# A change to a kernel

A Trainium2 kernel in raw Bass. Each change is traced through the code before it is run; then its result is given, and at the end why.

## The inputs

From the reference program:

~~~python
kernel_name = 'mk_early_fusion_d2_tok_img1024_r4_685913'
~~~

The reference program's inputs, by name, type and shape:

~~~text
x: float32 [16, 3, 96, 96]
txt: float32 [16, 128, 256]
L0_tok_cls_token: float32 [1, 1, 256]
L0_tok_cls_pos_embedding: float32 [1, 1, 256]
L0_tok_ln1_g: float32 [768]
L0_tok_ln1_b: float32 [768]
L0_tok_W: float32 [768, 256]
L0_tok_bias: float32 [256]
L0_tok_ln2_g: float32 [256]
L0_tok_ln2_b: float32 [256]
L0_attn_W_in: float32 [256, 560]
L0_attn_b_in: float32 [560]
L0_attn_A_log: float32 [16]
L0_attn_W_out: float32 [256, 256]
L0_attn_b_out: float32 [256]
L0_ffn_macro_w: float32 [256, 4]
L0_ffn_micro_w: float32 [4, 256, 2]
L0_ffn_gate_w: float32 [8, 256, 512]
L0_ffn_up_w: float32 [8, 256, 512]
L0_ffn_down_w: float32 [8, 512, 256]
L1_attn_Wq: float32 [256, 256]
L1_attn_bq: float32 [256]
L1_attn_Wk: float32 [256, 256]
L1_attn_bk: float32 [256]
L1_attn_Wv: float32 [256, 256]
L1_attn_bv: float32 [256]
L1_attn_Wf: float32 [256, 256]
L1_attn_bf: float32 [256]
L1_ffn_w1: float32 [4, 256, 1024]
L1_ffn_b1: float32 [4, 1024]
L1_ffn_w2: float32 [4, 1024, 256]
L1_ffn_b2: float32 [4, 256]
L1_ffn_wr: float32 [256, 4]
L1_ffn_br: float32 [4]
~~~

## The kernel

This version passes the check below. Parts that the changes do not touch are left out, as marked.

~~~python
from contextlib import ExitStack
import numpy as np
import concourse.bass as bass
from concourse import mybir
F32 = mybir.dt.float32
BF16 = mybir.dt.bfloat16
F16 = mybir.dt.float16
I32 = mybir.dt.int32
U32 = mybir.dt.uint32
ALU = mybir.AluOpType
ACT = mybir.ActivationFunctionType
AX = mybir.AxisListType.X
AXS = [mybir.AxisListType.X, mybir.AxisListType.XY]
P = 128
BATCH, TEXT, D = 16, 128, 256
GRID, PATCH, CH = 6, 16, 3
IMG = GRID * GRID + 1
SEQ = IMG + TEXT
PDIM = PATCH * PATCH * CH
PC = PDIM // P
KC = D // P
PER = 3
IT = -(-BATCH // PER)
IROWS = PER * IMG
IPAD = 112
LAST = BATCH - PER * (IT - 1)
NT = BATCH + IT
# ... lines 28 to 31 left out
EPS = 1e-5
G0, E0, F0 = 4, 2, 512
SLOT0 = (BATCH * SEQ + G0 * (P - 1)) // P
W0N = 2 * KC * F0 + (F0 // P) * D
E1, F1, TOPK = 4, 1024, 2
# ... lines 37 to 40 left out
W1N = KC * F1 + (F1 // P) * D
W1W = E1 * W1N
# ... lines 43 to 51 stand in the diff
NCOL = 22
NWS = KC * (96 + D + D + 12)
XW0 = G0 * E0 * W0N
SCALE = float(D) ** -0.5
NATT = 4 * KC * D + 3 * SEQ + P + SEQ
NSM1 = 4 * KC + (F1 // P) * E1 + E1
# ... lines 58 to 60 left out
AHEAD = 2
SAT = 17.0
def ceil_even(n):
    return n + n % 2
class Region:
    def __init__(self, t, words, at=0):
        self.t, self.words, self.at = t, words, at
    def take(self, shape, dt=F32):
        n = int(np.prod(shape))
        words = n if dt not in (BF16, F16) else ceil_even(n) // 2
        assert self.at + words <= self.words, (self.at, words, self.words)
        ap = self.t[:, self.at:self.at + words]
        self.at += ceil_even(words)
        if dt != F32:
            ap = ap.bitcast(dt)
        if len(shape) == 1:
            return ap
        names = "abcdef"[:len(shape)]
        kw = {c: s for c, s in zip(names[1:], shape[1:])}
        return ap.rearrange(f"p ({' '.join(names)}) -> p {' '.join(names)}", **kw)
class Chain:
    def __init__(self, eng, sem):
        self.eng, self.sem, self.n, self.loop = eng, sem, 0, None
    def link(self, ins):
        ins.then_inc(self.sem, 1)
        if self.loop is None:
            self.n += 1
            self.eng.wait_ge(self.sem, self.n)
        else:
            self.loop[1] += 1
            self.eng.wait_ge(self.sem, self.loop[0] * self.loop[2] + (self.n + self.loop[1]))
    def begin(self, i, per):
        self.loop = [i, 0, per]
    def end(self, trips):
# ... lines 95 to 123 left out
def known(i, value):
    return isinstance(i, int) and i == value
# ... lines 126 to 135 left out
def build(nc, txt, patches, wtok, cols, rows_a, consts, pe_table, wsmall, w0, wattn, rows_f, w1, wsmall1,
          b2rows, out):
    with ExitStack() as ctx:
        def sb(name, shape, dt=F32):
            return ctx.enter_context(nc.sbuf_tensor(name, shape, dt))
        def sem(name):
            return ctx.enter_context(nc.semaphore(name))
        h = sb("h", [P, NT, D])
        XW, YW = G0 * E0 * W0N, 16900
        X = sb("X", [P, XW])
        Y = sb("Y", [P, YW])
# ... lines 147 to 149 left out
        wsm = sb("wsm", [P, NWS])
# ... lines 151 to 153 left out
        stats = sb("stats", [P, NT, 2, 6])
        mv = sb("mv", [P, NT, 2])
        rs4 = sb("rs4", [P, 4, NT])
        var, std, rstd, newt = (rs4[:, i, :] for i in range(4))
# ... lines 158 to 172 left out
        tok = stats.rearrange("p t a b -> p (t a b)")[:, 0:3 * SLOT1].rearrange("p (i s) -> p i s", i=3)
        slote = sb("slote", [P, SLOT1], I32)
# ... lines 175 to 181 stand in the diff
        dest = sb("dest", [P, SLOT1], U32)
        k_ident = cst[:, 0:P]
        k_upper = cst[:, P:2 * P]
        at = 2 * P
# ... lines 186 to 188 left out
        k_slot = cst[:, at:at + SLOT1]; at += SLOT1
# ... lines 190 to 200 left out
        wr0 = rw.take([KC, 12])
# ... lines 202 to 213 left out
        pay = Region(Y, YW, pay_at).take([NT, PAY0])
        pT = ry.take([2, PC, IPAD])
        xn = ry.take([2, D])
        x2T = xn.rearrange("p a (k r) -> p a k r", k=KC)
        gT = ry.take([2, KC, P])
        petab = gT.rearrange("p a k n -> p (a k n)")[:, 0:D]
        rd = Region(Y, YW)
        xin = rd.take([2, PAY0])
        ybuf = rd.take([2, D])
# ... lines 223 to 227 left out
        hTh = rd.take([2, 4, P], F16)
        hTl = rd.take([2, 4, P], F16)
# ... lines 230 to 256 stand in the diff
        qT, kT = qkT[:, :, 0], qkT[:, :, 1]
        tcos = rx.take([2, KC, SEQ])
# ... lines 259 to 264 left out
        oTi = rx.take([KC, PB * IMG])
        nmax, smax, psum_, rsum = (rx.take([2]) for _ in range(4))
# ... lines 267 to 287 stand in the diff
        patches_loaded = sem("patches_loaded")
# ... lines 289 to 293 left out
        var_ready = sem("var_ready")
        std_ready = sem("std_ready")
# ... lines 296 to 304 left out
        xn_ready = sem("xn_ready")
        xn_tr = sem("xn_tr")
# ... lines 307 to 319 left out
        hb_added = sem("hb_added")
# ... lines 321 to 324 left out
        x2_copied = sem("x2_copied")
        stats_ready = sem("stats_ready")
# ... lines 327 to 344 left out
        y_done = sem("y_done")
        y_copied = sem("y_copied")
        y_out = [sem("y_out0"), sem("y_out1")]
        hot_ready = sem("hot_ready")
        map_psum = sem("map_psum")
# ... lines 350 to 357 stand in the diff
        amax_row = sem("amax_row")
        amax_psum = sem("amax_psum")
        scale_ready = sem("scale_ready")
        attn_loaded = sem("attn_loaded")
        xTi_copied = sem("xTi_copied")
# ... lines 363 to 365 left out
        k_psum = sem("k_psum")
        v_psum = sem("v_psum")
# ... lines 368 to 379 left out
        bf_added = sem("bf_added")
        h3_added = sem("h3_added")
# ... lines 382 to 388 stand in the diff
        biased = sem("biased")
# ... lines 390 to 401 left out
        y1_out = [sem(f"y1_out{i}") for i in range(4)]
# ... lines 403 to 406 left out
        def store_out(sp):
            sp.dma_start(out[:, IMG:SEQ, :].rearrange("b s d -> b (s d)"),
                         sum1[0:BATCH * P].rearrange("(b s) d -> b (s d)", s=P)).then_inc(out_written, 16)
# ... lines 410 to 432 stand in the diff
                if t:
                    product(t - 1, (t - 1) % 2)
            product(NT - 1, (NT - 1) % 2)
# ... lines 436 to 441 left out
        def pe_slots(pe, done, n, tiles, inrow, intile):
# ... lines 443 to 447 left out
            ins.then_inc(map_psum, 1)
        def dve_norm(dve, pay_):
            def norm(t, slot, j):
                nc.vector.tensor_scalar(pay_[:, bass.ds(t, 1), 0:D], h[:, bass.ds(t, 1), :], mv[:, bass.ds(t, 1), 0],
                                        rstd[:, bass.ds(t, 1)], ALU.subtract, ALU.mult).then_inc(xn_ready, 1)
            pipelined(dve, NT, norm)
        def moments_of_all(dve, chain, layer):
            dve.wait_ge(stats_ready, layer * NT)
            for t in range(NT):
                ins = nc.vector.bn_aggr(mv[:, t, :], stats[:, t, 0, :])
            chain.link(ins)
        def over(ap, n):
            return ap.unsqueeze(1).broadcast_to([P, n, NT])
        def first_max(chain, values, top, hot):
            chain.link(nc.vector.tensor_reduce(top, values.rearrange("p g t -> p t g"), AX, ALU.max))
            chain.link(nc.vector.tensor_tensor(hot, values, over(top, 4), ALU.is_equal))
            taken = newt
            chain.link(nc.vector.tensor_copy(taken, hot[:, 0, :]))
            for g in range(1, 4):
                chain.link(nc.vector.tensor_tensor(hot[:, g, :], hot[:, g, :], taken, ALU.is_gt))
# ... lines 468 to 478 stand in the diff
            chain.link(nc.vector.tensor_tensor(to, spare[:, 0:tiles], to, ALU.subtract))
            chain.link(nc.vector.tensor_tensor(to, to, from_, ALU.add))
        def positions(dve, chain, choices, tiles, done, inrow, intile, unit):
# ... lines 482 to 537 left out
            dve.wait_ge(map_psum, done + 1)
            tile_, row_, taken = (PS[:, 7, i * tiles:(i + 1) * tiles] for i in range(3))
            place, from_, to = (tok[:, i, 0:tiles] for i in range(3))
# ... lines 541 to 543 left out
            chain.link(nc.vector.tensor_scalar(from_, place, float(TOKENS), -float(TOKENS), ALU.is_ge, ALU.mult))
# ... lines 545 to 554 stand in the diff
                                               apply_absolute_value=True))
# ... lines 556 to 570 left out
        def pe_scale(pe, layer):
            pe.wait_ge(amax_ready, layer + 1)
            nc.tensor.transpose(PS[0:1, 3, 0:P], amax[:, 0:1], k_ident).then_inc(amax_psum, 1)
            pe.wait_ge(amax_row, layer + 1)
            nc.tensor.matmul(PS[:, 3, 256:257], onesf[0:1, :], amax[0:1, 1:2], start=True, stop=True).then_inc(amax_psum, 1)
# ... lines 576 to 586 stand in the diff
                         for w_ in (w_hi, w_lo))
        def pe_experts0(pe):
# ... lines 589 to 610 left out
            def product_out(i, s, w_):
# ... lines 612 to 619 left out
                if s == 1:
                    ins.then_inc(y_done, 1)
# ... lines 622 to 681 left out
        def dve_experts0(dve):
# ... lines 683 to 696 left out
            def split_h(i, s):
                dve.wait_ge(hT_hi, 2 * i + s + 1)
                nc.vector.scalar_tensor_tensor(out=hTl[:, s, :, :].rearrange("p c r -> p (c r)"), in0=PS[:, 4 + s, 0:F0],
                                               scalar=hscale[:, 0:1], in1=hTh[:, s, :, :].rearrange("p c r -> p (c r)"),
                                               op0=ALU.mult, op1=ALU.subtract).then_inc(hT_lo, 1)
# ... lines 702 to 719 left out
        def pool_slots0(pool):
            pool.wait_ge(rows_stored, 16)
            pool.wait_ge(source_ready, 1)
            pool.wait_ge(dest_ready, 1)
            def gather(n):
# ... lines 725 to 727 left out
                nc.gpsimd.indirect_dma_start(
# ... lines 729 to 738 stand in the diff
# ... lines 739 to 826 left out
        def dve_experts1(dve):
# ... lines 828 to 838 left out
            def split_h(i, s):
# ... lines 840 to 846 left out
                nc.vector.scalar_tensor_tensor(out=lo_, in0=act_, scalar=hscale[:, 2:3], in1=hi_, op0=ALU.mult,
                                               op1=ALU.subtract).then_inc(h1_lo, 1)
# ... lines 849 to 867 left out
        def pool_slots1(pool):
            pool.wait_ge(rows_stored, 32)
            pool.wait_ge(source_ready, 2)
            pool.wait_ge(dest_ready, 2)
            def gather(n):
# ... lines 873 to 875 left out
                nc.gpsimd.indirect_dma_start(
                    out=x1in[:, n // 2 % 2, n % 2, :], out_offset=None, in_=xs1,
                    in_offset=bass.IndirectOffsetOnAxis(ap=source[:, n:n + 1], axis=0)).then_inc(x1_in[n // 2 % 2], 16)
# ... lines 879 to 902 stand in the diff
            act_experts0(act)
# ... lines 904 to 910 stand in the diff
            pe.wait_ge(stage_free, AHEAD + XW // CW)
# ... lines 912 to 915 left out
# ... lines 916 to 926 stand in the diff
            moments_of_all(dve, chain, 1)
            inverse_roots()
            dve_norm(dve, pay)
            dve.wait_ge(stage_free, AHEAD + XW // CW)
# ... lines 931 to 955 left out
            for e in range(E0):
                chain.link(nc.vector.tensor_tensor(pay[:, :, D + e], u[:, e, :], a, ALU.mult))
# ... lines 958 to 986 stand in the diff
                    sp.dma_start(stage[:, k, :], w1[:, bass.ds((2 * n + k) * CW, CW)]).then_inc(stage_full[k], 16)
        def heads(eng, body):
            body(0, 0)
            body(1, 1)
            with eng.Fori(1, BATCH // 2 - 1) as j:
                body(2 * j, 0)
                body(2 * j + 1, 1)
# ... lines 994 to 1012 stand in the diff
                ins.then_inc(xn_tr, 1)
            def project(b, slot):
# ... lines 1015 to 1027 left out
                ins.then_inc(v_psum, 1)
            def scores(b, slot):
# ... lines 1030 to 1033 left out
                                               start=(m == 0), stop=(m == KC - 1))
                ins.then_inc(s_psum, 1)
            def transpose_p(b, slot):
                pe.wait_ge(p_normed, b + 1)
                nc.tensor.transpose(PS[:, 4, 0:P], pA, k_ident)
                nc.tensor.transpose(PS[:, 4, P:SEQ], pB[0:SEQ - P, 0:P], k_ident[0:SEQ - P, 0:SEQ - P])
                nc.tensor.transpose(PS[0:SEQ - P, 4, SEQ:2 * SEQ - P], pB[0:SEQ - P, P:SEQ],
                                    k_ident[0:SEQ - P, 0:SEQ - P]).then_inc(pt_psum, 1)
            def values(b, slot):
# ... lines 1043 to 1048 left out
                                           pT2[0:SEQ - P, :], start=False, stop=True)
# ... lines 1050 to 1064 stand in the diff
                if not known(b, 0):
# ... lines 1066 to 1071 left out
            for n in range(IT):
# ... lines 1073 to 1075 left out
                for m in range(KC):
                    ins = nc.tensor.matmul(PS[0:r, 6 - n, 0:D], oTi[:, m, n * IROWS:n * IROWS + r], wf[:, m, :],
# ... lines 1078 to 1091 stand in the diff
                act.wait_ge(s_max, b + 1)
# ... lines 1093 to 1099 left out
            def copy_ot(b):
                act.wait_ge(ot_psum, b + 1)
                o_ = PS[:, 5, 0:KC * SEQ].rearrange("p (k r) -> p k r", k=KC)
                nc.scalar.activation(oTb, o_[:, :, IMG:SEQ], ACT.Copy).then_inc(ot_copied, 1)
                nc.scalar.activation(oTi[:, :, bass.ds(b * IMG, IMG)], o_[:, :, 0:IMG], ACT.Copy).then_inc(ot_copied, 1)
# ... lines 1105 to 1117 stand in the diff
                chunk(b, slot, j)
# ... lines 1119 to 1123 left out
            run(BATCH - 2, 0, BATCH // 2 - 1)
# ... lines 1125 to 1155 stand in the diff
                if b < BATCH - 2:
                    image(b + 2)
# ... lines 1158 to 1173 stand in the diff
                    for m in range(KC):
                        nc.vector.scalar_tensor_tensor(out=tcos[:, i, m, :], in0=PS[:, bank, m * SEQ:(m + 1) * SEQ],
                                                       scalar=bias[:, m:m + 1], in1=k_cos, op0=ALU.add, op1=ALU.mult)
                        ins = nc.vector.scalar_tensor_tensor(
                            out=tsin[:, i, m, :], in0=PS[:, bank, (1 - m) * SEQ:(2 - m) * SEQ],
                            scalar=bias[:, 1 - m:2 - m], in1=k_sin if m else k_nsin, op0=ALU.add, op1=ALU.mult)
                    ins.then_inc(rope_mul, 1)
            def copy_v(b, slot):
                dve.wait_ge(v_psum, b + 1)
# ... lines 1183 to 1193 left out
            def normalise_p(b):
                dve.wait_ge(p_exp, b + 1)
                chain.link(nc.vector.reciprocal(rsum, psum_))
                nc.vector.tensor_scalar(pA, pA, rsum[:, 0:1], None, ALU.mult)
# ... lines 1198 to 1204 stand in the diff
                dve.wait_ge(h3_added, b + 1)
                nc.vector.bn_stats(stats[:, bass.ds(b, 1), 0, :], hb).then_inc(stats_ready, 1)
            chain.link(nc.vector.memset(smax[:, :], 0.0))
            chain.link(nc.vector.memset(psum_[:, :], 1.0))
# ... lines 1209 to 1223 stand in the diff
                if not known(b, 0):
# ... lines 1225 to 1233 left out
            batch(BATCH - 1, 1)
# ... lines 1235 to 1240 stand in the diff
                dve.wait_ge(h3_added, BATCH + n + 1)
                nc.vector.bn_stats(stats[:, BATCH + n, 0, :], h[:, BATCH + n, :]).then_inc(stats_ready, 1)
        def sp_layer1(sp):
            sp.wait_ge(h3_added, NT)
            sp.dma_start(sum1[0:TOKENS].rearrange("(t p) n -> p t n", p=P), h[:, :, :]).then_inc(sum_based, 16)
            store_rows(sp, xs1, pay1, 2)
# ... lines 1247 to 1254 stand in the diff
            for i, bank in enumerate(C_BANKS):
                nc.scalar.activation(rest1[:, 2 * i:2 * i + 2, :], PS[:, bank, :].rearrange("p (e n) -> p e n", e=2),
                                     ACT.Copy).then_inc(c_copied, 1)
# ... lines 1258 to 1264 stand in the diff
                    for c in range(F1 // P):
                        off = e * W1N + KC * F1 + c * D
# ... lines 1267 to 1271 left out
                ins.then_inc(c_psum, 1)
# ... lines 1273 to 1279 stand in the diff
            pe_slots(pe, 1, TOPK * NT, SLOT1, inrow1, intile1)
            pe.wait_ge(slots_ready, 2)
            pe.wait_ge(dest_ready, 2)
            pe_experts1(pe)
# ... lines 1284 to 1289 stand in the diff
                chain.link(nc.gpsimd.tensor_tensor(csum, csum, rest1[:, e, :], ALU.add))
            chain.link(nc.gpsimd.tensor_tensor(rest1, b2all, rest1, ALU.subtract))
# ... lines 1292 to 1298 stand in the diff
                chain.link(nc.vector.tensor_reduce(amax[:, 3:4], c_b1c, AX, ALU.max, apply_absolute_value=True))
                chain.link(nc.vector.scalar_tensor_tensor(out=a_, in0=a_, scalar=float(D), in1=amax[:, 3:4],
                                                          op0=ALU.mult, op1=ALU.add))
            dve.wait_ge(stage_free, AHEAD + XW // CW + W1W // CW)
# ... lines 1303 to 1306 left out
            nc.vector.tensor_tensor(lg, PS[:, 6, 0:4 * NT].rearrange("p (t g) -> p g t", g=4),
                                    c_br.unsqueeze(2).broadcast_to([P, 4, NT]), ALU.add).then_inc(logits_ready, 1)
# ... lines 1309 to 1313 left out
            nc.vector.tensor_tensor(rb[:, 1, :], v2, v1, ALU.subtract).then_inc(logits_ready, 1)
# ... lines 1315 to 1328 left out
        def _(sp):
# ... lines 1330 to 1337 left out
            with sp.Fori(0, XW // CW // 2) as n:
                for k in range(2):
                    sp.wait_ge(stage_free, 2 * n + (k + 1))
                    sp.dma_start(stage[:, k, :], w0[:, bass.ds((2 * n + k) * CW, CW)]).then_inc(stage_full[k], 16)
            sp_rest(sp)
            store_out(sp)
        def split_chunks(pool, hi, lo, words, first):
            for n in range(first, first + words // CW):
                cols_ = slice((n - first) * CW, (n - first + 1) * CW)
                if first == 0 and n == XNT_CHUNK:
                    pool.wait_ge(xn_tr, AHEAD + BATCH)
# ... lines 1349 to 1357 left out
        def _(pool):
# ... lines 1359 to 1366 left out
            nc.gpsimd.tensor_scalar(spare[:, :], k_slot, float(P), float(TOKENS), ALU.mult, ALU.add).then_inc(spare_ready, 1)
# ... lines 1368 to 1371 left out
        @block.scalar
# ... lines 1373 to 1381 stand in the diff
            act.wait_ge(small_loaded, 16 * NSMALL)
# ... lines 1383 to 1396 left out
            act.sem_inc(xT_copied, AHEAD)
            def copy_xT(t, rows, slot):
                act.wait_ge(xn_tr, t + 1 + AHEAD)
# ... lines 1400 to 1445 left out
        def _(pe):
# ... lines 1447 to 1495 left out
            def scan_sum():
                pe.wait_ge(sc_ready, 2)
                for t in range(NT):
# ... lines 1499 to 1501 left out
                    rows_ = P if t < BATCH else nb * IMG
# ... lines 1503 to 1540 left out
        @block.vector
# ... lines 1542 to 1556 stand in the diff
                for half in range(2):
                    ins = nc.vector.bn_stats(stats[0:IPAD, BATCH + j, half, :], pt[0:IPAD, j, half * 384:(half + 1) * 384])
# ... lines 1559 to 1563 left out
            for j in range(IT):
                nc.vector.tensor_scalar(pt[0:IPAD, j, :], pt[0:IPAD, j, :], mv[0:IPAD, BATCH + j, 0:1],
                                        rstd[0:IPAD, BATCH + j:BATCH + j + 1],
                                        ALU.subtract, ALU.mult).then_inc(patch_normed, 1)
# ... lines 1568 to 1611 left out
            image = h[0:IPAD, BATCH:NT, :]
# ... lines 1613 to 1624 left out
            def norm(t, rows, slot):
                dve.wait_ge(xn_tr, t + 1)
                nc.vector.tensor_scalar(xn[:, slot, :], h[:, bass.ds(t, 1), :], mv[:, bass.ds(t, 1), 0],
                                        rstd[:, bass.ds(t, 1)], ALU.subtract, ALU.mult).then_inc(xn_ready, 1)
# ... lines 1629 to 1649 left out
            for t in range(NT):
                g = (t if t < BATCH else (t - BATCH) * PER) // SB
                rows_ = P if t < BATCH else IROWS if t < NT - 1 else LAST * IMG
# ... lines 1653 to 1678 left out
def shape_constants():
# ... lines 1680 to 1682 left out
    at = 2 * P
# ... lines 1684 to 1689 left out
    c[:, at:at + 4 * NFULL] = np.tile(np.arange(NFULL) * P, 4); at += 4 * NFULL
# ... lines 1691 to 1708 left out
def lay_out(i):
# ... lines 1710 to 1734 left out
    wattn = np.concatenate([chunks(w, KC).reshape(P, -1) for w in (
# ... lines 1736 to 1739 left out
    small1 = np.zeros((P, NSM1), np.float32)
    at = 4 * KC
# ... lines 1742 to 1767 left out
~~~

## The check

Each version is built for the chip and then run in the instruction-level simulator with its race detector on. The run must end, and the outputs must be finite and agree with the reference within bounds. A version can fail by a data race, a semaphore race, a deadlock, NaN or inf, wrong values, a read of memory that it has not written, or a refusal by the build. The simulator fills memory that was never written with NaN and refuses most reads of bytes that still belong to an earlier tile. The race detector takes semaphore waits and drains, with what follows from them, as order. Queue order serves between TensorE's matmuls and transposes, except in the row-tile case below; on another engine it does not order a compute instruction's write after an earlier compute instruction's read, whatever the distance. It also counts as data races, when nothing orders them, two engines on one PSUM bank and 32-partition quadrant, reads included; two matmuls from different row tiles of one tiling mode into one bank and quadrant; and two Pool instructions in which different Q7 cores both read or both write the same 16 partitions, the cores being counted from each operand's start partition. A wait on an engine's compute instruction covers its earlier compute instructions. Most reads of SBUF or PSUM bytes last written under another tensor's name are refused, padding included.

## Change 1, to the kernel above

~~~diff
--- before.py
+++ after.py
@@ -43,9 +43,7 @@
 PAY0 = D + E0
 PAY1 = D + E1
 TOKENS = NT * P
-DUMP = 2 * TOKENS
-RUNS = [(0, 6, P), (6, 6, P), (12, 4, P), (BATCH, IT - 1, IROWS), (NT - 1, 1, LAST * IMG)]
-BACK_DVE, BACK_POOL = (0, 2), (1, 3, 4)
+BACK = (((BATCH, 1), (0, 4)), ((BATCH + 1, IT - 1),), ((4, BATCH - 4),))
 CW = 1024
 NFULL = -(-BATCH * SEQ // P)
 NCST = 3 * P + NT + 4 * NT + 4 * NFULL + SLOT1 + NT + TOPK * NT + 3
@@ -175,7 +173,7 @@
         spare = sb("spare", [P, SLOT1])
         PS = ctx.enter_context(nc.psum_tensor("PS", [P, 8, 512], F32))
         xs0 = nc.dram_tensor("xs0", [TOKENS, PAY0], F32).ap()
-        ys0 = nc.dram_tensor("ys0", [DUMP + SLOT0, D], F32).ap()
+        sum0 = nc.dram_tensor("sum0", [TOKENS + SLOT0 * P, D], F32).ap()
         xs1 = nc.dram_tensor("xs1", [TOKENS, PAY1], F32).ap()
         sum1 = nc.dram_tensor("sum1", [TOKENS + SLOT1 * P, D], F32).ap()
         source = sb("source", [P, SLOT1], U32)
@@ -230,27 +228,32 @@
         hots0 = Region(Y, YW, rd.at)
         inrow0, intile0 = hots0.take([NT, P], BF16), hots0.take([NT, 3, SLOT0], BF16)
         assert hots0.at <= pay_at
-        back = rd.take([NT, D])
+        assert rd.at <= NT * PAY1
+        ra1 = Region(Y, YW)
+        pay1 = ra1.take([NT, PAY1])
+        wattn_sb = ra1.take([NATT])
+        wq, wk, wv, wf = (wattn_sb[:, i * KC * D:(i + 1) * KC * D].rearrange("p (k n) -> p k n", k=KC) for i in range(4))
+        tab = wattn_sb[:, 4 * KC * D:NATT]
+        k_cos, k_sin, k_nsin = (tab[:, i * SEQ:(i + 1) * SEQ] for i in range(3))
+        k_maskA, k_maskB = tab[:, 3 * SEQ:3 * SEQ + P], tab[:, 3 * SEQ + P:4 * SEQ + P]
+        w1l = ra1.take([W1W], F16)
         xnt = X[:, XW - BATCH * D:XW].rearrange("p (t n) -> p t n", t=BATCH)
         XNT_CHUNK = (XW - BATCH * D - XW // 2) // (CW // 2)
-        end = Region(X, XW, XW - (NSM1 + 2 * (F1 // P) * E1 + 2 * E1 * D))
-        small1 = end.take([NSM1])
+        rl = Region(wsm, NWS)
+        rowsF = rl.take([2, D])
+        small1 = rl.take([NSM1])
         wr1 = small1[:, 0:4 * KC].rearrange("p (k e) -> p k e", k=KC)
         c_b1c = small1[:, 4 * KC:4 * KC + (F1 // P) * E1]
         c_br = small1[:, NSM1 - E1:NSM1]
-        gb1 = end.take([(F1 // P) * E1])
-        gbh, gbl = end.take([(F1 // P) * E1], F16), end.take([(F1 // P) * E1], F16)
+        gb1 = rl.take([(F1 // P) * E1])
+        gbh, gbl = rl.take([(F1 // P) * E1], F16), rl.take([(F1 // P) * E1], F16)
+        XE = XW - W1W // 2 - 2 * E1 * D
+        end = Region(X, XW, XE)
+        w1h = end.take([W1W], F16)
         b2all = end.take([E1, D])
         rest1 = end.take([E1, D])
-        XE = XW - (NSM1 + 2 * (F1 // P) * E1 + 2 * E1 * D)
         rx = Region(X, XE)
-        wq, wk, wv, wf = (rx.take([KC, D]) for _ in range(4))
-        tab = X[:, 4 * KC * D:NATT]
-        k_cos, k_sin, k_nsin = (tab[:, i * SEQ:(i + 1) * SEQ] for i in range(3))
-        k_maskA, k_maskB = tab[:, 3 * SEQ:3 * SEQ + P], tab[:, 3 * SEQ + P:4 * SEQ + P]
-        rx.at = ceil_even(NATT)
-        rowsF = rx.take([2, D])
-        xnF = rx.take([2, D])
+        xnF = rx.take([IT + 2, D])
         xTi = rx.take([KC, PB * IMG])
         xTb = rx.take([2, KC, SEQ])
         qkT = rx.take([2, 2, KC, SEQ])
@@ -267,21 +270,16 @@
         rg = Region(X, XE)
         early = Region(X, XE, rg.at)
         inrow1, intile1 = early.take([TOPK * NT, P], BF16), early.take([TOPK * NT, 3, SLOT1], BF16)
-        back1 = rg.take([NT, D])
         hh1 = rg.take([2, 4, T1])
-        assert early.at <= rg.at
-        pay1 = rg.take([NT, PAY1])
-        back0 = pay1.rearrange("p t n -> p (t n)")[:, 0:NT * D].rearrange("p (t n) -> p t n", t=NT)
         wall1 = rg.take([SLOT1])
         bias1 = rg.take([2, F1 // P])
-        x2G = rg.take([2, KC, P])
         x1in = rg.take([2, 2, PAY1])
         y1buf = rg.take([2, 2, D])
         x1h, x1l = rg.take([2, KC, T1], F16), rg.take([2, KC, T1], F16)
         h1Th, h1Tl = rg.take([2, 4, T1], F16), rg.take([2, 4, T1], F16)
+        assert early.at <= rg.at
+        x2G = rg.take([2, KC, P])
         csum = rg.take([D])
-        w1h = Y[:, 0:W1W // 2].bitcast(F16)
-        w1l = Y[:, W1W // 2:W1W].bitcast(F16)
         w0h = X[:, 0:XW // 2].bitcast(F16)
         w0l = X[:, XW // 2:XW].bitcast(F16)
         text_loaded = sem("text_loaded")
@@ -350,8 +348,13 @@
         source_ready = sem("source_ready")
         dest_ready = sem("dest_ready")
         rows_stored = sem("rows_stored")
-        taken_back = [sem(f"taken_back{i}") for i in range(len(RUNS))]
-        added_back = sem("added_back")
+        sum0_based = sem("sum0_based")
+        back_stats = sem("back_stats")
+        xi_ready = sem("xi_ready")
+        xi_tr = sem("xi_tr")
+        bi_added = sem("bi_added")
+        b2_loaded = sem("b2_loaded")
+        h_loaded = [sem(f"h_loaded{i}") for i in range(len(BACK))]
         out_written = sem("out_written")
         slots_ready = sem("slots_ready")
         amax_ready = sem("amax_ready")
@@ -382,7 +385,6 @@
         small1_loaded = sem("small1_loaded")
         rest_ready = sem("rest_ready")
         c_copied = sem("c_copied")
-        added_pool = sem("added_pool")
         gb_ready = sem("gb_ready")
         gb_split = sem("gb_split")
         c_psum = sem("c_psum")
@@ -410,23 +412,25 @@
             image = sum1[BATCH * P:TOKENS].rearrange("(j r) d -> j r d", r=P)
             for i in range(PER):
                 n = len(range(i, BATCH, PER))
-                sp.dma_start(out[i:BATCH:PER, 0:IMG, :], image[0:n, i * IMG:(i + 1) * IMG, :]).then_inc(out_written, 16)
+                sp.dma_start(out[i:BATCH:PER, 0:IMG, :].rearrange("b s d -> b (s d)").rearrange("b (q e) -> q b e", q=16),
+                             image[0:n, i * IMG:(i + 1) * IMG, :].rearrange("b s d -> b (s d)")
+                             .rearrange("b (q e) -> q b e", q=16)).then_inc(out_written, 16)
             sp.wait_ge(out_written, 16 * (1 + PER))
         def act_dispatch(act, before, x2T_, bank0):
             def copies(t, slot, j):
-                act.wait_ge(xn_tr, before[0] * NT + AHEAD + t + 1)
+                act.wait_ge(xn_tr, before[0] + AHEAD + t + 1)
                 nc.scalar.activation(x2T_[:, slot, :, :], PS[:, bank0 + slot, 0:KC * P].rearrange("p (k r) -> p k r", k=KC),
                                      ACT.Copy).then_inc(x2_copied, 1)
             pipelined(act, NT, copies)
         def pe_route(pe, before, x2T_, pay_, weights, n, bank0):
             def product(t, slot):
-                pe.wait_ge(x2_copied, before[1] * NT + t + 1)
+                pe.wait_ge(x2_copied, before[1] + t + 1)
                 for k in range(KC):
                     ins = nc.tensor.matmul(PS[:, 6, bass.ds(t * n, n)], x2T_[:, slot, k, :], weights[:, k, :],
                                            start=(k == 0), stop=(k == KC - 1))
                 ins.then_inc(route_psum, 1)
             for t in range(NT):
-                pe.wait_ge(xn_ready, before[0] * NT + t + 1)
+                pe.wait_ge(xn_ready, before[0] + t + 1)
                 for k in range(KC):
                     ins = nc.tensor.transpose(PS[:, bank0 + t % 2, k * P:(k + 1) * P], pay_[:, t, k * P:(k + 1) * P], k_ident)
                 ins.then_inc(xn_tr, 1)
@@ -468,11 +472,6 @@
                 chain.link(nc.vector.tensor_tensor(taken, taken, hot[:, g, :], ALU.max))
         def sum_over(chain, out_, values):
             chain.link(nc.vector.tensor_reduce(out_, values.rearrange("p g t -> p t g"), AX, ALU.add))
-        def dest_of_choice(dve, chain, tiles, from_, to, taken, place):
-            chain.link(nc.vector.tensor_scalar(from_, k_slot[:, 0:tiles], float(DUMP), None, ALU.add))
-            chain.link(nc.vector.tensor_tensor(to, from_, taken, ALU.mult))
-            chain.link(nc.vector.tensor_tensor(to, from_, to, ALU.subtract))
-            chain.link(nc.vector.tensor_tensor(to, to, place, ALU.add))
         def dest_of_token(dve, chain, tiles, from_, to, taken):
             dve.wait_ge(spare_ready, 2)
             chain.link(nc.vector.tensor_tensor(to, spare[:, 0:tiles], taken, ALU.mult))
@@ -545,10 +544,7 @@
             chain.link(nc.vector.tensor_tensor(from_, from_, place, ALU.add))
             nc.vector.tensor_copy(source[:, 0:tiles], from_).then_inc(source_ready, 1)
             dve.wait_ge(source_ready, done + 1)
-            if choices == 1:
-                dest_of_choice(dve, chain, tiles, from_, to, taken, place)
-            else:
-                dest_of_token(dve, chain, tiles, from_, to, taken)
+            dest_of_token(dve, chain, tiles, from_, to, taken)
             nc.vector.tensor_copy(dest[:, 0:tiles], to).then_inc(dest_ready, 1)
         def dve_bound(dve, chain, weights, bound):
             chain.link(nc.vector.tensor_reduce(amax[:, 0:1], weights, AXS[len(weights.shape) - 2], ALU.max,
@@ -576,11 +572,6 @@
         def store_rows(sp, rows_, pay_, n):
             sp.wait_ge(pay_ready, n)
             sp.dma_start(rows_.rearrange("(t p) n -> p t n", p=P), pay_).then_inc(rows_stored, 16)
-        def take_back(sp, results, choice, buffer, k):
-            tile0, n, r = RUNS[k]
-            rows_ = results[choice * TOKENS + tile0 * P:choice * TOKENS + (tile0 + n) * P, :]
-            sp.dma_start(buffer[0:r, tile0:tile0 + n, :], rows_.rearrange("(t p) n -> p t n", p=P)[0:r, :, :])\
-                .then_inc(taken_back[k], 16)
         def expert_weights(pe, w_hi, w_lo, words, i, experts):
             e = pe.value_load(slote[0:1, bass.ds(i, 1)], min_val=0, max_val=experts - 1)
             return tuple(w_.rearrange("p (e n) -> p e n", n=words)[:, bass.ds(e, 1), :].rearrange("p e n -> p (e n)")
@@ -729,10 +720,12 @@
                     out=xin[:, n % 2, :], out_offset=None, in_=xs0,
                     in_offset=bass.IndirectOffsetOnAxis(ap=source[:, n:n + 1], axis=0)).then_inc(x_in[n % 2], 16)
             def send(i):
+                if i == 0:
+                    pool.wait_ge(sum0_based, 16)
                 pool.wait_ge(y_copied, i + 1)
                 nc.gpsimd.indirect_dma_start(
-                    out=ys0, out_offset=bass.IndirectOffsetOnAxis(ap=dest[:, i:i + 1], axis=0),
-                    in_=ybuf[:, i % 2, :], in_offset=None).then_inc(y_out[i % 2], 16)
+                    out=sum0, out_offset=bass.IndirectOffsetOnAxis(ap=dest[:, i:i + 1], axis=0),
+                    in_=ybuf[:, i % 2, :], in_offset=None, compute_op=ALU.add).then_inc(y_out[i % 2], 16)
             pool_slots(pool, SLOT0, 3, gather, send)
         def pe_experts1(pe):
             def transpose_x(i, slot, j):
@@ -879,24 +872,35 @@
             def send(i):
                 if i == 0:
                     pool.wait_ge(sum_based, 16)
-                else:
-                    pool.wait_ge(y1_out[(i - 1) % 4], 16 * ((i - 1) // 4 + 1))
+                elif i % 2 == 0:
+                    for before in (i - 2, i - 1):
+                        pool.wait_ge(y1_out[before % 4], 16 * (before // 4 + 1))
                 pool.wait_ge(y1_copied, i + 1)
                 nc.gpsimd.indirect_dma_start(
                     out=sum1, out_offset=bass.IndirectOffsetOnAxis(ap=dest[:, i:i + 1], axis=0),
                     in_=y1buf[:, i // 2 % 2, i % 2, :], in_offset=None, compute_op=ALU.add).then_inc(y1_out[i % 4], 16)
             pool_slots(pool, SLOT1, 8, gather, send)
         def sp_rest(sp):
+            sp.wait_ge(hb_added, NT)
+            sp.dma_start(sum0[0:TOKENS].rearrange("(t p) n -> p t n", p=P), h[:, :, :]).then_inc(sum0_based, 16)
             store_rows(sp, xs0, pay, 1)
+            sp.wait_ge(rows_stored, 16)
+            sp.wait_ge(map_psum, 1)
+            sp.wait_ge(y_done, 2)
+            sp.dma_start(wattn_sb, wattn).then_inc(attn_loaded, 16)
+            sp.dma_start(rowsF.rearrange("p a n -> p (a n)"), rows_f.broadcast_to([P, 2 * D])).then_inc(attn_loaded, 16)
+            sp.dma_start(small1, wsmall1).then_inc(small1_loaded, 16)
             for k in range(2):
                 sp.wait_ge(y_out[k], 16 * ((SLOT0 + 1 - k) // 2))
-            for k in range(len(RUNS)):
-                take_back(sp, ys0, 0, back, k)
+            for k, parts in enumerate(BACK):
+                for t, n in parts:
+                    sp.dma_start(h[:, t:t + n, :], sum0[t * P:(t + n) * P].rearrange("(t p) n -> p t n", p=P))\
+                        .then_inc(h_loaded[k], 16)
             sp_attention(sp)
             sp_layer1(sp)
         def act_rest(act, roots):
             roots(5)
-            act_dispatch(act, (1, 0), x2T, 0)
+            act_dispatch(act, (NT, 0), x2T, 0)
             act.wait_ge(logits_ready, 1)
             nc.scalar.activation(rb[:, :, :], ra[:, :, :], ACT.Sigmoid).then_inc(sig_ready, 1)
             act.wait_ge(scale_ready, 1)
@@ -904,7 +908,7 @@
             act_attention(act, roots)
             act_layer1(act, roots)
         def pe_rest(pe):
-            pe_route(pe, (1, 0), x2T, pay, wr0, 12, 0)
+            pe_route(pe, (NT, 0), x2T, pay, wr0, 12, 0)
             pe_scale(pe, 0)
             pe_count(pe, 0)
             pe_slots(pe, 0, NT, SLOT0, inrow0, intile0)
@@ -916,11 +920,6 @@
             pe_layer1(pe)
         def pool_rest(pool):
             pool_slots0(pool)
-            for k in BACK_POOL:
-                t, n, r = RUNS[k]
-                pool.wait_ge(taken_back[k], 16)
-                nc.gpsimd.tensor_tensor(h[0:r, t:t + n, :], h[0:r, t:t + n, :], back[0:r, t:t + n, :], ALU.add)\
-                    .then_inc(added_pool, 1)
             pool_attention(pool)
             pool_layer1(pool)
         def dve_rest(dve, chain, inverse_roots):
@@ -958,29 +957,13 @@
             dve.sem_inc(pay_ready, 1)
             positions(dve, chain, 1, SLOT0, 0, inrow0, intile0, 1)
             dve_experts0(dve)
-            for k in BACK_DVE + BACK_POOL:
-                t, n, r = RUNS[k]
-                if k in BACK_DVE:
-                    dve.wait_ge(taken_back[k], 16)
-                    nc.vector.tensor_tensor(h[0:r, t:t + n, :], h[0:r, t:t + n, :], back[0:r, t:t + n, :], ALU.add)\
-                        .then_inc(added_back, 1)
-                    dve.wait_ge(added_back, BACK_DVE.index(k) + 1)
-                else:
-                    dve.wait_ge(added_pool, BACK_POOL.index(k) + 1)
-                for i in range(t, t + n):
-                    nc.vector.bn_stats(stats[:, i, 0, :], h[:, i, :]).then_inc(stats_ready, 1)
             dve_attention(dve, chain, inverse_roots)
             dve_layer1(dve, chain, inverse_roots)
         NF = 2 * NT
         def sp_attention(sp):
-            sp.wait_ge(y_done, SLOT0)
-            sp.dma_start(X[:, 0:NATT], wattn).then_inc(attn_loaded, 16)
-            sp.dma_start(rowsF.rearrange("p a n -> p (a n)"), rows_f.broadcast_to([P, 2 * D])).then_inc(attn_loaded, 16)
-            sp.dma_start(small1, wsmall1).then_inc(small1_loaded, 16)
-            sp.dma_start(b2all.rearrange("p a n -> p (a n)"), b2rows.broadcast_to([P, E1 * D])).then_inc(small1_loaded, 16)
+            sp.wait_ge(h_loaded[2], 16)
+            sp.dma_start(b2all.rearrange("p a n -> p (a n)"), b2rows.broadcast_to([P, E1 * D])).then_inc(b2_loaded, 16)
             first = XW // CW
-            sp.wait_ge(added_back, len(BACK_DVE))
-            sp.wait_ge(added_pool, len(BACK_POOL))
             with sp.Fori(0, W1W // CW // 2) as n:
                 for k in range(2):
                     sp.wait_ge(stage_free, first + 2 * n + (k + 1))
@@ -994,19 +977,17 @@
             body(BATCH - 2, 0)
             body(BATCH - 1, 1)
         def pe_attention(pe):
-            pe.wait_ge(attn_loaded, 32)
-            for n in range(IT):
-                pe.wait_ge(xn_ready, NF + n + 1)
-                if n:
-                    pe.wait_ge(xTi_copied, n)
+            def image(n):
+                pe.wait_ge(xi_ready, n + 1)
+                if n >= 3:
+                    pe.wait_ge(xTi_copied, n - 1)
                 for k in range(KC):
-                    ins = nc.tensor.transpose(PS[:, 7, k * P:(k + 1) * P], xnF[:, n % 2, k * P:(k + 1) * P], k_ident)
-                ins.then_inc(xn_tr, 1)
+                    ins = nc.tensor.transpose(PS[:, 6, n % 2 * D + k * P:n % 2 * D + (k + 1) * P],
+                                              xnF[:, 2 + n, k * P:(k + 1) * P], k_ident)
+                ins.then_inc(xi_tr, 1)
             def text(b, slot):
-                pe.wait_ge(xn_ready, NF + IT + b + 1)
-                if known(b, 0):
-                    pe.wait_ge(xTi_copied, IT)
-                else:
+                pe.wait_ge(xn_ready, NF + b + 1)
+                if not known(b, 0):
                     pe.wait_ge(xTb_copied, b)
                 for k in range(KC):
                     ins = nc.tensor.transpose(PS[:, 7, k * P:(k + 1) * P], xnF[:, slot, k * P:(k + 1) * P], k_ident)
@@ -1050,15 +1031,22 @@
                 ins.then_inc(ot_psum, 1)
             def out_text(b, slot):
                 pe.wait_ge(ot_copied, 2 * b + 2)
+                if known(b, 0):
+                    pe.wait_ge(xTi_copied, IT)
                 wait_from(pe, h3_added, b)
                 for m in range(KC):
                     ins = nc.tensor.matmul(PS[:, 6, 0:D], oTb[:, m, :], wf[:, m, :], start=(m == 0), stop=(m == KC - 1))
                 ins.then_inc(pr_psum, 1)
+            image(0)
             text(0, 0)
             text(1, 1)
+            pe.wait_ge(attn_loaded, 32)
             project(0, 0)
             def batch(b, slot):
                 scores(b, slot)
+                if known(b, 0):
+                    for n in range(1, IT):
+                        image(n)
                 if not known(b, BATCH - 1):
                     project(b + 1, 1 - slot)
                 transpose_p(b, slot)
@@ -1078,14 +1066,15 @@
                                            start=(m == 0), stop=(m == KC - 1))
                 ins.then_inc(pr_psum, 1)
         def act_attention(act, roots):
-            roots(6)
-            for n in range(IT):
-                act.wait_ge(xn_tr, AHEAD + NF + n + 1)
+            act.wait_ge(small1_loaded, 16)
+            nc.scalar.activation(gb1, c_b1c, ACT.Gelu).then_inc(gb_ready, 1)
+            def image(n):
+                act.wait_ge(xi_tr, n + 1)
                 nc.scalar.activation(xTi[:, :, n * IROWS:(n + 1) * IROWS],
-                                     PS[:, 7, 0:KC * P].rearrange("p (k r) -> p k r", k=KC)[:, :, 0:IROWS],
+                                     PS[:, 6, n % 2 * D:(n % 2 + 1) * D].rearrange("p (k r) -> p k r", k=KC)[:, :, 0:IROWS],
                                      ACT.Copy).then_inc(xTi_copied, 1)
             def text(b, slot):
-                act.wait_ge(xn_tr, AHEAD + NF + IT + b + 1)
+                act.wait_ge(xn_tr, AHEAD + NF + b + 1)
                 nc.scalar.activation(xTb[:, slot, :, IMG:SEQ], PS[:, 7, 0:KC * P].rearrange("p (k r) -> p k r", k=KC),
                                      ACT.Copy).then_inc(xTb_copied, 1)
             def exps(b):
@@ -1105,13 +1094,18 @@
             def chunk(n, k, j):
                 act.wait_ge(stage_full[k], 16 * (XW // CW // 2 + j + 1))
                 nc.scalar.activation(w1h[:, bass.ds(n * CW, CW)], stage[:, k, :], ACT.Copy).then_inc(w_high, 1)
-            act.wait_ge(small1_loaded, 32)
-            nc.scalar.activation(gb1, c_b1c, ACT.Gelu).then_inc(gb_ready, 1)
+            roots(6, 0, BATCH + 1)
+            image(0)
             text(0, 0)
             text(1, 1)
+            roots(7, BATCH + 1, IT - 1)
+            for n in range(1, IT):
+                image(n)
             def run(b, slot, j):
                 exps(b)
                 copy_pt(b)
+                if known(b, 1):
+                    roots(8, 4, BATCH - 4)
                 if not (isinstance(b, int) and b >= BATCH - 2):
                     text(b + 2, slot)
                 copy_ot(b)
@@ -1125,31 +1119,36 @@
             run(BATCH - 1, 1, BATCH // 2 - 1)
         def pool_attention(pool):
             pool.wait_ge(attn_loaded, 32)
-            pool.wait_ge(xTi_copied, IT)
             def image(b):
-                pool.wait_ge(xn_tr, AHEAD + NF + IT + b + 1)
+                if b % PER == 0:
+                    pool.wait_ge(xTi_copied, b // PER + 1)
+                if b >= 2:
+                    pool.wait_ge(k_psum, b - 1)
+                    pool.wait_ge(v_psum, b - 1)
                 nc.gpsimd.tensor_copy(xTb[:, b % 2, :, 0:IMG], xTi[:, :, b * IMG:(b + 1) * IMG]).then_inc(xTb_image, 1)
             def rope(b):
                 for i in range(2):
                     pool.wait_ge(rope_mul, 2 * b + i + 1)
                     nc.gpsimd.tensor_tensor(qkT[:, b % 2, i], tcos[:, i], tsin[:, i], ALU.add).then_inc(rope_done, 1)
             def bias(b):
-                pool.wait_ge(xn_ready, NF + IT + b + 1)
+                pool.wait_ge(xn_ready, NF + b + 1)
                 nc.gpsimd.tensor_tensor(h[:, b, :], h[:, b, :], rowsF[:, 1, :], ALU.add).then_inc(bf_added, 1)
             def low(n):
                 k = n % 2
                 pool.wait_ge(w_high, XW // CW - ALONE + n + 1)
                 nc.gpsimd.tensor_tensor(w1l[:, n * CW:(n + 1) * CW], stage[:, k, :], w1h[:, n * CW:(n + 1) * CW],
                                         ALU.subtract).then_inc(stage_free, 1)
-            for n in range(IT):
-                pool.wait_ge(xn_ready, NF + n + 1)
+            def image_bias(n):
+                pool.wait_ge(xi_ready, n + 1)
                 nc.gpsimd.tensor_tensor(h[:, BATCH + n, :], h[:, BATCH + n, :], rowsF[:, 1, :], ALU.add)\
-                    .then_inc(bf_added, 1)
+                    .then_inc(bi_added, 1)
             image(0)
             image(1)
+            rope(0)
             bias(0)
             bias(1)
-            rope(0)
+            for n in range(IT):
+                image_bias(n)
             for b in range(BATCH):
                 if b < BATCH - 1:
                     rope(b + 1)
@@ -1158,16 +1157,23 @@
                     bias(b + 2)
                 low(b)
         def dve_attention(dve, chain, inverse_roots):
-            moments_of_all(dve, chain, 2)
-            inverse_roots()
-            dve.wait_ge(y_done, SLOT0)
-            def norm(n, t, slot):
-                dve.wait_ge(xn_tr, NF + n + 1)
+            def stats_of(tiles):
+                for i in tiles:
+                    nc.vector.bn_stats(stats[:, i, 0, :], h[:, i, :]).then_inc(back_stats, 1)
+            def moments_back(t, n, tiles, counted):
+                dve.wait_ge(back_stats, counted)
+                for i in tiles:
+                    ins = nc.vector.bn_aggr(mv[:, i, :], stats[:, i, 0, :])
+                chain.link(ins)
+                inverse_roots(t, n)
+            def norm(b, t, slot):
+                dve.wait_ge(xn_tr, NF + b + 1)
                 nc.vector.tensor_scalar(xnF[:, slot:slot + 1, :], h[:, bass.ds(t, 1), :], mv[:, bass.ds(t, 1), 0],
                                         rstd[:, bass.ds(t, 1)], ALU.subtract, ALU.mult).then_inc(xn_ready, 1)
-            for n in range(IT):
-                norm(n, BATCH + n, n % 2)
-            dve.wait_ge(attn_loaded, 32)
+            def norm_image(n):
+                t = BATCH + n
+                nc.vector.tensor_scalar(xnF[:, 2 + n, :], h[:, t, :], mv[:, t, 0:1], rstd[:, t:t + 1],
+                                        ALU.subtract, ALU.mult).then_inc(xi_ready, 1)
             def rope(b):
                 for i, (bank, bias, done) in enumerate(((0, c_bq, q_psum), (1, c_bk, k_psum))):
                     dve.wait_ge(done, b + 1)
@@ -1198,7 +1204,7 @@
                 nc.vector.tensor_scalar(pB[0:SEQ - P, :], pB[0:SEQ - P, :], rsum[0:SEQ - P, 1:2], None, ALU.mult)\
                     .then_inc(p_normed, 1)
             def add_text(b):
-                dve.wait_ge(bf_added, IT + b + 1)
+                dve.wait_ge(bf_added, b + 1)
                 dve.wait_ge(pr_psum, b + 1)
                 hb = h[:, bass.ds(b, 1), :]
                 nc.vector.tensor_tensor(hb, PS[:, 6, 0:D].unsqueeze(1), hb, ALU.add).then_inc(h3_added, 1)
@@ -1209,15 +1215,34 @@
             dve.wait_ge(gb_ready, 1)
             chain.link(nc.vector.tensor_copy(gbh, gb1))
             nc.vector.tensor_tensor(gbl, gb1, gbh, ALU.subtract).then_inc(gb_split, 1)
-            norm(IT, 0, 0)
-            norm(IT + 1, 1, 1)
+            dve.wait_ge(y_done, SLOT0)
+            dve.wait_ge(h_loaded[0], 16 * len(BACK[0]))
+            stats_of((BATCH, 0, 1, 2, 3))
+            moments_back(0, BATCH + 1, (BATCH, 0, 1, 2, 3), 5)
+            norm_image(0)
+            norm(0, 0, 0)
+            norm(1, 1, 1)
+            dve.wait_ge(h_loaded[1], 16 * len(BACK[1]))
+            stats_of(range(BATCH + 1, NT))
+            dve.wait_ge(attn_loaded, 32)
             rope(0)
             copy_v(0, 0)
+            moments_back(BATCH + 1, IT - 1, range(BATCH + 1, NT), IT + 4)
+            for n in range(1, IT):
+                norm_image(n)
+            dve.wait_ge(h_loaded[2], 16 * len(BACK[2]))
+            stats_of(range(4, 8))
             def batch(b, slot):
                 maxima(b)
                 if not (isinstance(b, int) and b >= BATCH - 2):
-                    norm(b + (IT + 2), b + 2, slot)
+                    norm(b + 2, b + 2, slot)
+                if known(b, 0):
+                    stats_of(range(8, 12))
                 normalise_p(b)
+                if known(b, 0):
+                    stats_of(range(12, BATCH))
+                if known(b, 1):
+                    moments_back(4, BATCH - 4, range(4, BATCH), NT)
                 if not known(b, BATCH - 1):
                     rope(b + 1)
                     copy_v(b + 1, 1 - slot)
@@ -1235,6 +1260,7 @@
             add_text(BATCH - 1)
             for n in range(IT):
                 r = tile_rows(BATCH + n)
+                dve.wait_ge(bi_added, n + 1)
                 dve.wait_ge(pr_psum, BATCH + n + 1)
                 hb = h[0:r, BATCH + n, :]
                 nc.vector.tensor_tensor(hb, PS[0:r, 6 - n, 0:D], hb, ALU.add).then_inc(h3_added, 1)
@@ -1247,8 +1273,8 @@
             for k in range(4):
                 sp.wait_ge(y1_out[k], 16 * ((SLOT1 + 3 - k) // 4))
         def act_layer1(act, roots):
-            roots(7)
-            act_dispatch(act, (3, 1), x2G, 1)
+            roots(9)
+            act_dispatch(act, (NF + BATCH, NT), x2G, 1)
             act.wait_ge(logits_ready, 3)
             nc.scalar.activation(rb[:, 0, :], rb[:, 1, :], ACT.Exp).then_inc(sig_ready, 1)
             act.wait_ge(c_psum, 2)
@@ -1258,7 +1284,7 @@
             act.wait_ge(scale_ready, 2)
             act_experts1(act)
         def pe_layer1(pe):
-            pe.wait_ge(small1_loaded, 32)
+            pe.wait_ge(small1_loaded, 16)
             def biases_out(first):
                 for e in (first, first + 1):
                     n = 0
@@ -1273,7 +1299,7 @@
             pe.wait_ge(stage_free, AHEAD + XW // CW + W1W // CW)
             pe.wait_ge(gb_split, 1)
             biases_out(0)
-            pe_route(pe, (3, 1), x2G, pay1, wr1, 4, 1)
+            pe_route(pe, (NF + BATCH, NT), x2G, pay1, wr1, 4, 1)
             pe_scale(pe, 1)
             biases_out(2)
             pe_count(pe, 1)
@@ -1284,6 +1310,7 @@
         def pool_layer1(pool):
             chain = Chain(pool, rest_ready)
             pool.wait_ge(c_copied, 2)
+            pool.wait_ge(b2_loaded, 16)
             chain.link(nc.gpsimd.tensor_tensor(rest1, rest1, b2all, ALU.add))
             chain.link(nc.gpsimd.tensor_tensor(csum, rest1[:, 0, :], rest1[:, 1, :], ALU.add))
             for e in (2, 3):
@@ -1292,7 +1319,7 @@
             chain.link(nc.gpsimd.tensor_tensor(rest1, rest1, csum.unsqueeze(1).broadcast_to([P, E1, D]), ALU.add))
             pool_slots1(pool)
         def dve_layer1(dve, chain, inverse_roots):
-            moments_of_all(dve, chain, 3)
+            moments_of_all(dve, chain, 2)
             inverse_roots()
             dve_norm(dve, pay1)
             def add_bias(a_):
@@ -1373,9 +1400,9 @@
         def _(act):
             chain = Chain(act, act_done)
             pair_of = [0]
-            def roots(n):
+            def roots(n, t=0, m=NT):
                 act.wait_ge(var_ready, n)
-                nc.scalar.activation(std, var, ACT.Sqrt).then_inc(std_ready, 1)
+                nc.scalar.activation(std[:, t:t + m], var[:, t:t + m], ACT.Sqrt).then_inc(std_ready, 1)
             def high_half(high, n, k, j):
                 act.wait_ge(stage_full[k], 16 * (j + 1))
                 nc.scalar.activation(high[:, bass.ds(n * CW, CW)], stage[:, k, :], ACT.Copy).then_inc(w_high, 1)
@@ -1542,15 +1569,16 @@
         def _(dve):
             chain = Chain(dve, dve_done)
             ln_count = [0]
-            def inverse_roots():
-                nc.vector.tensor_scalar(var, mv[:, :, 1], EPS, None, ALU.add).then_inc(var_ready, 1)
+            def inverse_roots(t=0, m=NT):
+                of = slice(t, t + m)
+                nc.vector.tensor_scalar(var[:, of], mv[:, of, 1], EPS, None, ALU.add).then_inc(var_ready, 1)
                 ln_count[0] += 1
                 dve.wait_ge(std_ready, ln_count[0])
-                chain.link(nc.vector.reciprocal(rstd, std))
-                chain.link(nc.vector.tensor_tensor(newt, rstd, rstd, ALU.mult))
-                chain.link(nc.vector.tensor_tensor(newt, newt, var, ALU.mult))
-                chain.link(nc.vector.tensor_scalar(newt, newt, -0.5, 1.5, ALU.mult, ALU.add))
-                chain.link(nc.vector.tensor_tensor(rstd, rstd, newt, ALU.mult))
+                chain.link(nc.vector.reciprocal(rstd[:, of], std[:, of]))
+                chain.link(nc.vector.tensor_tensor(newt[:, of], rstd[:, of], rstd[:, of], ALU.mult))
+                chain.link(nc.vector.tensor_tensor(newt[:, of], newt[:, of], var[:, of], ALU.mult))
+                chain.link(nc.vector.tensor_scalar(newt[:, of], newt[:, of], -0.5, 1.5, ALU.mult, ALU.add))
+                chain.link(nc.vector.tensor_tensor(rstd[:, of], rstd[:, of], newt[:, of], ALU.mult))
             chain.link(nc.vector.memset(mv[:, :, :], 0.0))
             dve.wait_ge(patches_loaded, 16)
             for j in range(IT):
~~~

### Trace

1. The diff in order.
 - Constants: `DUMP`, `RUNS` and `BACK_*` go. `BACK` becomes three groups of h tiles: (16,1)+(0,4); (17,5); (4,12).
 - DRAM: `ys0` becomes `sum0`. `send` of layer 0 now accumulates into it.
 - Layout: `pay1`, `wattn_sb` and `w1l` go to Y. `rowsF`, `small1` and `gb*` go to `wsm`. `w1h`, `b2all` and `rest1` go to the end of X. `xnF` has IT+2 slots.
 - Semaphores: `sum0_based`, `back_stats`, `xi_ready`, `xi_tr`, `bi_added`, `b2_loaded` and `h_loaded[3]` are new.
 - Output store: reshaped to 16 rows outermost. `act_dispatch` and `pe_route` take absolute counts.
 - `dest_of_choice` goes; `dest_of_token` serves both layers.
 - `send` of layer 1 waits on every second trip.
 - `sp_rest`: base store of h, early attention loads, h reloads.
 - `pe_attention`: image transposes move from bank 7 to bank 6, in halves of D columns.
 - `act_attention`: Gelu first, `roots` on tile ranges, `image(n)` reads bank 6.
 - Pool: image copies and biases are reordered.
 - DVE: statistics and moments by group; `y_done` wait placed later.
 - Layer 1: wait counts renumbered.

2. Sizes. IT = 6, NT = 22, IMG = 37, SEQ = 165. `pay1` takes 22·260 = 5720 words. NATT = 2048 + 495 + 128 + 165 = 2836. W1W = 4·4096 = 16384 F16, which is 8192 words. Y needs 5720 + 2836 + 8192 = 16748 of 16900 words. In `wsm`, 512 + 44 + 32 + 16 + 16 = 620 of NWS = 1240 words. Both fit.

3. Layer 0 accumulation. Can a send land before the base? `send(0)` waits `sum0_based` 16, and Pool is the only sender. Each slot tile carries tokens of distinct rows, and layer 0 has one choice per token, so two sends share no real row; spare rows lie after TOKENS. `h` is reloaded after both `y_out` counts, which follow `sum0_based`, so the store has finished reading h. That closes.

4. Layer 1 sends. `send(2)` waits sends 0 and 1; `send(1)` waits neither. May sends 0 and 1 meet on a row? Slots 2k and 2k+1 would have to belong to one expert's group, where a token appears once. The unit argument of `positions` for layer 1 is in left-out lines, so this stays unsettled.

5. Counts of `var_ready`. Five calls precede; groups are 6, 7, 8, and layer 1 is 9. DVE calls `moments_back` for BATCH+1 tiles, IT−1 tiles, then 12 tiles, and `inverse_roots` in layer 1. ACT calls `roots(6)`, `roots(7)`, `roots(8)` in `run` for b = 1, then `roots(9)`. Slices agree. `back_stats` reaches 5, then 10 = IT+4, then 22 = NT. These agree.

6. Could the new order deadlock? DVE needs `rope(0)` inputs from `project(0)`, which needs `xTb` from ACT text and Pool image; Pool's `image(0)` needs `xTi_copied` 1, from ACT `image(0)`, from PE `image(0)`, from `xi_ready` 1. After `copy_v(0)` DVE asks `roots(7)`, which ACT reaches after `text(1,1)`. Then `norm_image(1..5)` feed PE after `scores(0)`. No cycle shows.

7. `attn_loaded` targets in Y. `wattn` is loaded after `rows_stored` 16, `map_psum` 1 and `y_done` 2, so `pay` and `hots0` have been read. The assertion `rd.at <= NT * PAY1` keeps the experts' buffers out of `wattn_sb`. That closes on the printed lines.

8. Image transposes. PE writes
`PS[:, 6, n % 2 * D + k * P:n % 2 * D + (k + 1) * P]`,
with D = 256. Even n uses columns 0–255, odd n columns 256–511: both halves sit in bank 6, one 2 KiB bank of 512 fp32. ACT reads the same half with `PS[:, 6, n % 2 * D:(n % 2 + 1) * D]`. The only reuse guard is `if n >= 3: pe.wait_ge(xTi_copied, n - 1)`. Does anything keep PE off bank 6 while ACT reads the other half?
 - n = 0: PE writes half 0; ACT copies it and sets `xTi_copied` 1.
 - n = 1: no guard. Yet `scores(0)` runs first, on rope results that needed `project(0)`, hence Pool's `image(0)`, hence `xTi_copied` 1. Ordered.
 - n = 2: no guard. PE waits only `xi_ready` 3. DVE issues `norm_image(1)` and `norm_image(2)` one after the other with no wait on ACT. Once `image(1)` bumps `xi_tr` to 2, ACT reads bank 6 columns 256–511 while PE writes bank 6 columns 0–255.
 - n = 3: waits `xTi_copied` 2, the copy of image 1. The copy of image 2 (count 3) is unordered with this write.
 - n = 5: waits 4; the copy of image 4 (count 5) is unordered.
 Both parties cover all 128 partitions, so every quadrant matches.

9. Can another semaphore order the pair at n = 2? PE's instructions between `image(1)` and `image(2)` are none: the loop `for n in range(1, IT): image(n)` is back to back. `xi_ready` comes from DVE, whose chain before `norm_image(2)` contains `std_ready` from `roots(7)`, which ACT issues before its own `image(1)`. So nothing from the copy of image 1 reaches PE before the write. The Trainium skill's PSUM page states that a different address in the same bank and quadrant still collides, and that disjoint columns raise the error. The passing code had waited `xTi_copied` n on each trip.

10. A second place: `dve.wait_ge(y_done, SLOT0)` formerly preceded the memsets of `smax` and `psum_`, both inside `rx` of X, where `w0h` lies. It now follows them. Whether `dve_experts0` ends behind the last `y_done` is in lines left out; this stays possible only.

11. Layer 1 counts: `act_dispatch` waits AHEAD + NF + BATCH + t + 1. `xn_tr` by then has AHEAD + 22 + 22 (NF) + 16, as images count on `xi_tr`. `x2_copied` base NT fits. `stats_ready` at `2 * NT` fits, since the middle pass uses `back_stats`.

12. Weighing: step 8 gives unordered PE write and ACT read of one bank on every schedule, since the detector goes by order rather than timing. Step 10 would be of the same kind. No deadlock or bad value is found ahead of it. The forecast is a data race, as a PSUM bank conflict in bank 6 between the transpose of image 2 and the copy of image 1.

Verdict before the run: it fails with a data race (chance of passing: 6 in 100).

### Result

The version failed with a data race.

~~~text
PsumBankConflict: PSUM bank conflict (core 0): Activation READ(PS) and the earlier PE WRITE(PS) both use PSUM bank 6, partitions 0-31, and nothing orders them: the earlier instruction is PE instruction #1826 and engine Activation is only synchronized with PE instructions through #1824.
Prior Instruction I-4198 :  PE Matmult out=[dt.float32@PS_set+3200:[[4096, 128], [1, 128]]] in=[dt.float32@cst_set:[[695, 128], [1, 128]], dt.float32@X_set+1152:[[24576, 128], [1, 128]]] start_tensor_calc=True stop_tensor_calc=True is_transpose=True tile_size=(128, 128) tile_position=(0, 0)  update:S[xi_tr]++1
Current Instruction I-1583 : ACT Activation wait:S[xi_tr]>=2 out=[dt.float32@X_set+2159:[[24576, 128], [666, 2], [1, 111]]] in=[dt.float32@PS_set+3328:[[4096, 128], [128, 2], [1, 111]], 0, 1, 0] func=ActivationFunctionType.Copy  update:S[xTi_copied]++1
~~~

## Trying a fix

Steps 8 and 9 found it. `PS_set+3200` and `X_set+1152` are image 2, k = 1, written by PE #1826; `PS_set+3328` and `X_set+2159` are ACT's copy of image 1. PE #1824 ended image 1. PE must wait for n copies before image n.

~~~diff
--- before.py
+++ after.py
@@ -980,6 +980,6 @@
             def image(n):
                 pe.wait_ge(xi_ready, n + 1)
-                if n >= 3:
-                    pe.wait_ge(xTi_copied, n - 1)
+                if n:
+                    pe.wait_ge(xTi_copied, n)
                 for k in range(KC):
                     ins = nc.tensor.transpose(PS[:, 6, n % 2 * D + k * P:n % 2 * D + (k + 1) * P],
~~~

Each image transpose now follows the copy of the previous image, so bank 6 has one user at a time; `out_text` already waits for all IT copies. The copy of image n - 1 depends only on transposes that PE has issued and on `roots(7)`, so no cycle appears. The bank halves and the counts stay as they are. The remaining risk is a later fault in the reordered attention or layer 1, or step 10's memsets, which this run did not report. Chance of passing: 70 in 100.

The patched version passed the check.

The run confirms that the wait closes the conflict; the patched version was not run on a chip. It cures the fault: each image transpose in bank 6 is now ordered after the copy of the previous image. The overlap that the two halves were to allow between neighbouring images is given up. The forecast's "depends only on transposes that PE has issued and on `roots(7)`" is false: image 0's copy follows `roots(6, 0, BATCH + 1)` and the `small1_loaded` wait.

## Why change 1 failed

The rule is on the PSUM page of the Trainium skill: two engines may not access one bank and quadrant at once, disjoint columns included. The page reports an error status and wrong data on trn2, so a chip whose accesses overlap is harmed; this kernel was not run there.

Before the change these transposes used bank 7, and `if n: pe.wait_ge(xTi_copied, n)` put each one after the copy of the previous image.

The trace in hindsight. The forecast of the trace was right. Steps 8 and 9 decided it, and step 12 named the very pair reported. One slip, in step 9: "had waited `xTi_copied` n on each trip" is false for n = 0, where `if n:` skips the wait; trips 1 to 5 had it. The layout line of step 1 is loose: `w1l` already lay in Y, and `b2all` and `rest1` keep their places at the end of X.

Step 8's ordering of n = 1 leans on the left-out body of `project`; the message, naming image 2, fits it. Steps 4 and 10 rested on left-out lines. The patched version keeps the same layer 1 sends and the same early memsets, and the check reported neither as a fault; that settles nothing about a chip.

To carry over. When a change brings accesses of two engines into one PSUM bank, or thins a wait between them, check every pair that shares a 32-partition quadrant for an order, on each trip and reads included, since the bank and quadrant count, not the columns.
